# A change to a kernel

A Trainium2 kernel in Tile for eight cores. Each change is traced through the code before it is run; then its result is given, and at the end why.

## The inputs

From the reference program:

~~~python
kernel_name = 'mk_adj_ffn_d1_adj_r2_c0cf47'
_drawn_inputs = setup_float32
def setup_float32(seed: int=0):
    np.random.seed(seed)
    _w = jnp.asarray
    def _rec_inputs():
        import jax
        import jax.numpy as jnp
        _gk = jax.random.key(0)
        x = 7.22e-05 + 1 * jax.random.normal(jax.random.fold_in(_gk, 1), (64, 128, 512), jnp.float32)
        _a = jax.random.bernoulli(jax.random.fold_in(_gk, 2), 0.125, (64, 128, 128))
        _a = jnp.logical_or(_a, jnp.swapaxes(_a, -1, -2))
        _a = jnp.logical_or(_a, jnp.eye(128, dtype=bool))
        _af = _a.astype(jnp.float32)
        _af = _af * jax.random.uniform(jax.random.fold_in(_gk, 3), (64, 128, 128), jnp.float32, 0.05, 4.42607)
        adj = _af
        return (x, adj)
    x, adj = _rec_inputs()
    def _L0_gnn_setup():
        import jax, jax.numpy as jnp
        import numpy as np
        NUM_HEADS = 16
        key = jax.random.key(0)
        ks = jax.random.split(key, 7)
        B, N, D = (16, 256, 512)
        return {'x': jax.random.normal(ks[0], (B, N, D), dtype=jnp.float32), 'spatial_encoding': jax.random.normal(ks[1], (B, N, N), dtype=jnp.float32), 'edge_encoding': jax.random.normal(ks[2], (B, N, N), dtype=jnp.float32), 'Wq': jax.random.normal(ks[3], (D, D), dtype=jnp.float32) * D ** (-0.5), 'Wk': jax.random.normal(ks[4], (D, D), dtype=jnp.float32) * D ** (-0.5), 'Wv': jax.random.normal(ks[5], (D, D), dtype=jnp.float32) * D ** (-0.5), 'Wo': jax.random.normal(ks[6], (D, D), dtype=jnp.float32) * D ** (-0.5)}
    _L0_gnn_all = _L0_gnn_setup()
    _L0_gnn_in = {k: v for k, v in _L0_gnn_all.items() if k in ('Wq', 'Wk', 'Wv', 'Wo')}
    del _L0_gnn_all
    def _L0_ffn_setup():
        import jax, jax.numpy as jnp
        import numpy as np
        B, S, D, E, K = (4, 1024, 512, 8, 2)
        EPS, W_THRES, TEMP = (0.0001, 0.1, 1.0)
        key = jax.random.key(0)
        k1, k2, k3, k4, k5 = jax.random.split(key, 5)
        x = jax.random.normal(k1, (B, S, D), dtype=jnp.float32)
        gate_W = jax.random.normal(k2, (D, E), dtype=jnp.float32) * 0.02
        gate_b = jnp.zeros((E,), dtype=jnp.float32)
        expert_W = jax.random.normal(k3, (E, D, D), dtype=jnp.float32) * 0.02
        expert_b = jnp.zeros((E, D), dtype=jnp.float32)
        return {'x': x, 'gate_W': gate_W, 'gate_b': gate_b, 'expert_W': expert_W, 'expert_b': expert_b}
    _L0_ffn_all = _L0_ffn_setup()
    _L0_ffn_in = {k: v for k, v in _L0_ffn_all.items() if k in ('gate_W', 'gate_b', 'expert_W', 'expert_b')}
    del _L0_ffn_all
    return {'x': x, 'adj': adj, 'L0_gnn_Wq': _L0_gnn_in['Wq'], 'L0_gnn_Wk': _L0_gnn_in['Wk'], 'L0_gnn_Wv': _L0_gnn_in['Wv'], 'L0_gnn_Wo': _L0_gnn_in['Wo'], 'L0_ffn_gate_W': _L0_ffn_in['gate_W'], 'L0_ffn_gate_b': _L0_ffn_in['gate_b'], 'L0_ffn_expert_W': _L0_ffn_in['expert_W'], 'L0_ffn_expert_b': _L0_ffn_in['expert_b']}
def setup_float32(seed=0):
    import zlib
    import numpy as np
    out = dict(_drawn_inputs(seed))
    spreads = {'L0_ffn_gate_b': (0.0, 0.1), 'L0_ffn_expert_b': (0.0, 0.1)}
    factors = {}
    for name, (base, spread) in spreads.items():
        noise = np.random.default_rng([zlib.crc32(name.encode()), seed]).standard_normal(out[name].shape)
        drawn = base * np.exp(spread * noise) if base else spread * noise
        out[name] = jnp.asarray(drawn.astype(out[name].dtype))
    for name, factor in factors.items():
        out[name] = (out[name] * factor).astype(out[name].dtype)
    return out
def setup_inputs():
    return {k: jnp.asarray(v).astype(jnp.bfloat16) for k, v in setup_float32(0).items()}
~~~

## The kernel

This version passes the check below.

~~~python
from contextlib import nullcontext
import numpy as np
import ml_dtypes
from concourse import mybir
import concourse.bass as bass
from concourse.libnrt import (
    PhysicalAddress,
    get_dma_mask_from_physical,
    logical_to_physical_core_id,
)
BF = mybir.dt.bfloat16
F32 = mybir.dt.float32
U32 = mybir.dt.uint32
ALU = mybir.AluOpType
ACT = mybir.ActivationFunctionType
AX = mybir.AxisListType
ENG = mybir.EngineType
NB = 8
EPS = 1e-4
WTH = 0.1
def input_shard_spec():
    m = ("core_a", "core_b", "hbm")
    return {"x": (m, None, None), "adj": (m, None, None)}
def kernel(tc, ins, outs):
    nc = tc.nc
    out = outs[0]
    x, adj = ins["x"], ins["adj"]
    pid_sp = nc.sync.partition_id()
    is0 = pid_sp == 0
    bf = ml_dtypes.bfloat16
    ident_np = np.eye(128, dtype=np.float32).astype(bf)
    sel_np = np.zeros((128, 4, 128), np.float32)
    for i in range(4):
        for g in range(4):
            sel_np[32 * i + g, g, :] = 1.0
    blk_np = np.zeros((128, 32), np.float32)
    for p in range(128):
        blk_np[p, p % 32] = 2.0
    const_d = nc.inline_tensor(np.concatenate([ident_np, blk_np.astype(bf)], axis=1))
    sel_d = nc.inline_tensor(sel_np.reshape(128, 512).astype(bf))
    selc_np = np.zeros((128, 4, 128), np.float32)
    for i in range(2):
        for q in range(4):
            selc_np[36 * i + q, q, :] = 1.0
    selc_d = nc.inline_tensor(selc_np.reshape(128, 512).astype(bf))
    with (
        tc.tile_pool(name="cst", bufs=1) as cst,
        tc.tile_pool(name="sb", bufs=2) as sb,
        tc.tile_pool(name="small", bufs=2) as sm,
        tc.tile_pool(name="psS", bufs=1, space=bass.MemoryType.PSUM) as psS,
        tc.tile_pool(name="psB", bufs=1, space=bass.MemoryType.PSUM) as psB,
    ):
        const = cst.tile([128, 160], BF, name="const")
        sel_t = cst.tile([128, 512], BF, name="sel")
        xs = [cst.tile([128, 2, 512], BF, name=f"xs{p}") for p in range(4)]
        adjs = cst.tile([128, NB, 128], BF, name="adjs")
        adjR = [cst.tile([128, 4, 4, 128], BF, name=f"adjR{h}") for h in range(2)]
        adjT = [None] * NB
        adjTa = cst.tile([128, 4, 3, 128], BF, name="adjTa")
        adjTb = cst.tile([128, 4, 4, 128], BF, name="adjTb")
        adT = nc.dram_tensor("adT", [128, 896], BF)
        wraw = [cst.tile([128, 4, 512], BF, name=f"wraw{i}") for i in range(4)]
        wT = [cst.tile([128, 4, 512], BF, name=f"wT{i}") for i in range(4)]
        ew = cst.tile([128, 4, 8 * 512], BF, name="ew")
        warm = cst.tile([128, 512], BF, name="warm")
        recv = nc.dram_tensor("recv", [NB + 1, 7, 128, 512], BF)
        ebp = cst.tile([128, 512], BF, name="ebp")
        selc_t = cst.tile([128, 512], BF, name="selc")
        cbp = [cst.tile([128, 4, 32], BF, name=f"cbp{i}") for i in range(2)]
        gw = cst.tile([128, 4, 8], BF, name="gw")
        gb = cst.tile([128, 8], BF, name="gb")
        xnT = [cst.tile([128, 4, 256], BF, name=f"xnT{p}") for p in range(4)]
        QT = [cst.tile([128, 4, 256], BF, name=f"QT{p}") for p in range(4)]
        KT = [cst.tile([128, 4, 256], BF, name=f"KT{p}") for p in range(4)]
        V = [cst.tile([128, 16, 33], BF, name=f"V{b}") for b in range(NB)]
        negm = [cst.tile([128, 4, 32], BF, name=f"negm{i}") for i in range(2)]
        iota8 = cst.tile([128, 8], F32, name="iota8")
        nhalf = cst.tile([128, 2], F32, name="nhalf")
        order = ["B0", "B1", "B2", "B3"]
        held = set()
        def bank(shape=(128, 512), dt=F32, hold=False):
            t = next(q for q in order if q not in held)
            order.remove(t)
            order.append(t)
            if hold:
                held.add(t)
            return psB.tile(list(shape), dt, name=t.lower(), tag=t), t
        def release(t):
            held.discard(t)
            order.remove(t)
            order.append(t)
        ident = const[:, 0:128]
        blk = const[:, 128:160].unsqueeze(1).to_broadcast([128, 4, 32])
        sel = sel_t[:].rearrange("p (g m) -> p g m", g=4)
        selc = selc_t[:].rearrange("p (q m) -> p q m", q=4)
        W = [ins["L0_gnn_Wq"], ins["L0_gnn_Wk"], ins["L0_gnn_Wv"], ins["L0_gnn_Wo"]]
        xr = x.rearrange("(p b) n d -> p n b d", b=2)
        def wload(eng, i):
            eng.dma_start(wraw[i][:], W[i].rearrange("(c p) d -> p c d", p=128))
        nc.vector.memset(warm[:], 0.0)
        nc.gpsimd.memset(nhalf[:], -0.5)
        nc.gpsimd.memset(ebp[64:96, :], 0.0)
        wq = W[0].rearrange("(c p) d -> p c d", p=128)
        nc.sync.dma_start(xs[0][:, 0, :], xr[0][:, 0, :])
        nc.scalar.dma_start(xs[0][:, 1, :], xr[0][:, 1, :])
        nc.sync.dma_start(const[:], const_d[:, :])
        nc.sync.dma_start(wraw[0][:, 2:4, :], wq[:, 2:4, :])
        nc.scalar.dma_start(wraw[0][:, 0:2, :], wq[:, 0:2, :])
        for c in (0, 2):
            nc.sync.dma_start(wraw[1][:, c:c + 2, :],
                              W[1].rearrange("(c p) d -> p c d", p=128)[:, c:c + 2, :])
        nc.sync.dma_start(xs[1][:], xr[1])
        nc.sync.dma_start(adjs[:], adj.rearrange("b n m -> n b m"))
        wload(nc.sync, 2)
        def adj_rows(batches):
            for b in batches:
                for i in range(4):
                    nc.sync.dma_start(
                        adjR[b // 4][32 * i:32 * i + 32, :, b % 4, :],
                        adj[b].rearrange("(j r) m -> r j m", j=4))
        def late_loads():
            adj_rows(range(1, 4))
            nc.sync.dma_start(gw[:], ins["L0_ffn_gate_W"].rearrange("(c p) e -> p c e", p=128))
            nc.sync.dma_start(gb[:], ins["L0_ffn_gate_b"].rearrange("(o e) -> o e", o=1).to_broadcast([128, 8]))
            nc.sync.dma_start(selc_t[:], selc_d[:, :])
            nc.sync.dma_start(ebp[64:72, :], ins["L0_ffn_expert_b"][:, :])
            nc.sync.dma_start(xs[3][:], xr[3])
            for e in range(8):
                nc.sync.dma_start(
                    ew[:, :, e * 512:(e + 1) * 512],
                    ins["L0_ffn_expert_W"][e].rearrange("(c p) f -> p c f", p=128),
                )
            adj_rows(range(4, NB))
        nc.sync.dma_start(sel_t[:], sel_d[:, :])
        adj_rows([0])
        wload(nc.sync, 3)
        nc.sync.dma_start(xs[2][:], xr[2])
        for t in negm:
            nc.vector.memset(t[:], 0.0)
        for t in cbp:
            nc.gpsimd.memset(t[:], 0.0)
        for b in range(NB):
            nc.gpsimd.memset(V[b][:, :, 32:33], 1.0)
        nc.gpsimd.iota(iota8[:], pattern=[[1, 8]], base=0, channel_multiplier=0,
                       allow_small_or_imprecise_dtypes=True)
        with tc.collective(
            replica_groups=[list(range(8))], shared_outs=[recv[:, :, :, :]], sems=NB + 1
        ) as cc:
            def ln_stats(srcs, tag):
                n = len(srcs)
                mv = sm.tile([128, n, 2], F32, name="mv", tag="mv" + tag)
                rs = sm.tile([128, n], F32, name="rs", tag="rs" + tag)
                for q, src in enumerate(srcs):
                    st = sm.tile([128, 6], F32, name="bnst", tag="bnst" + tag)
                    nc.vector.bn_stats(st[:], src)
                    nc.vector.bn_aggr(mv[:, q, :], st[:])
                nc.gpsimd.tensor_scalar(rs[:], mv[:, :, 1], 1e-5, None, op0=ALU.add)
                nc.gpsimd.tensor_tensor(rs[:], rs[:], nhalf[:, 0:n], op=ALU.pow)
                return mv, rs
            def ln_apply(dst, src, mv, rs, q):
                nc.vector.tensor_scalar(
                    dst, src, mv[:, q, 0:1], rs[:, q:q + 1],
                    op0=ALU.subtract, op1=ALU.mult,
                )
            def transpose4(dst, src, dve=False):
                ps = bank([128, 4, 128], BF)[0]
                for k in range(4):
                    nc.tensor.transpose(ps[:, k, :], src[:, k * 128:(k + 1) * 128], ident)
                if dve:
                    nc.vector.tensor_copy(dst, ps)
                else:
                    nc.scalar.copy(dst, ps)
            def wtrans(i, hf, tag, dve):
                ps = mm_tile(tag, [128, 4, 256], BF)
                for c in range(2):
                    for kd in range(4):
                        nc.tensor.transpose(
                            ps[:, kd, c * 128:(c + 1) * 128],
                            wraw[i][:, 2 * hf + c, kd * 128:(kd + 1) * 128], ident,
                        )
                d = wT[i][:, :, hf * 256:(hf + 1) * 256]
                if dve:
                    nc.vector.tensor_copy(d, ps[:])
                else:
                    nc.scalar.copy(d, ps[:])
            def x_t(p, q, xn, tag=None, dve=None):
                ps = mm_tile(tag, [128, 4, 128], BF)
                for k in range(4):
                    nc.tensor.transpose(ps[:, k, :], xn[:, k * 128:(k + 1) * 128], ident)
                evac(xnT[p][:, :, q * 128:(q + 1) * 128], ps[:], dve)
            def ln1_stats(p):
                return ln_stats([xs[p][:, q, :] for q in range(2)], "a")
            def ln1_apply(p, l):
                tr = []
                for q in range(2):
                    xn = sb.tile([128, 512], BF, name="xn", tag="xn", bufs=4)
                    ln_apply(xn[:], xs[p][:, q, :], *l, q)
                    tr.append(lambda q=q, xn=xn: x_t(p, q, xn))
                return tr
            early = [0]
            def mm_tile(tag=None, shape=(128, 512), dt=F32):
                if tag is None:
                    return bank(shape, dt)[0]
                return psS.tile(list(shape), dt, name="mms", tag=tag)
            def evac(d, ps, dve=None, scale=1.0):
                if dve is None:
                    dve = early[0]
                if dve:
                    nc.vector.tensor_scalar(d, ps, scale, None, op0=ALU.mult)
                else:
                    nc.scalar.activation(d, ps, ACT.Copy, scale=scale)
            def proj_qk(p, i, oo, tag=None, dve=None):
                ps = mm_tile(tag)
                for q in range(2):
                    o = 2 * oo + q
                    for k in range(4):
                        nc.tensor.matmul(
                            ps[:, q * 256:(q + 1) * 256],
                            wT[i][:, k, o * 128:(o + 1) * 128],
                            xnT[p][:, k, :], start=(k == 0), stop=(k == 3),
                        )
                d = (QT, KT)[i][p][:, 2 * oo:2 * oo + 2, :]
                pr = ps[:].rearrange("p (q t) -> p q t", q=2)
                evac(d, pr, dve, 512.0 ** -0.5 if i == 0 else 1.0)
            def proj_v(b, tag=None, dve=None):
                ps = mm_tile(tag)
                p, q = divmod(b, 2)
                for k in range(4):
                    nc.tensor.matmul(
                        ps[:], xnT[p][:, k, q * 128:(q + 1) * 128], wT[2][:, k, :],
                        start=(k == 0), stop=(k == 3),
                    )
                evac(V[b][:, :, 0:32], ps[:].rearrange("p (h d) -> p h d", h=16), dve)
            def proj(p):
                r = []
                for i in range(2):
                    for oo in range(2):
                        r.append(lambda i=i, oo=oo: proj_qk(p, i, oo))
                for q in range(2):
                    r.append(lambda q=q: proj_v(2 * p + q))
                return r
            def adj_t(b, tag=None, dve=None):
                ps = mm_tile(tag)
                for j in range(4):
                    for i in range(4):
                        nc.tensor.matmul(
                            ps[32 * i:32 * i + 32, j * 128:(j + 1) * 128],
                            adjs[:, b, 32 * j:32 * j + 32], ident,
                            start=True, stop=True, tile_position=(0, 32 * i),
                            skip_group_check=True,
                        )
                adjT[b] = sb.tile([128, 4, 128], BF, name="adjT", tag="adjT", bufs=1)
                evac(adjT[b][:].rearrange("p j n -> p (j n)"), ps[:], dve)
            def adj_ts():
                ps = mm_tile(None, [128, 7, 128], BF)
                for k in range(7):
                    nc.tensor.transpose(ps[:, k, :], adjs[:, 1 + k, :], ident)
                aT = cst.tile([128, 7, 128], BF, name="aT")
                nc.scalar.copy(aT[:], ps[:])
                nc.sync.dma_start(adT[:, :], aT[:].rearrange("p b n -> p (b n)"))
                for t, b0, nb in ((adjTa, 1, 3), (adjTb, 4, 4)):
                    for i in range(4):
                        nc.sync.dma_start(
                            t[32 * i:32 * i + 32].rearrange("r j b n -> r j (b n)"),
                            adT[:, (b0 - 1) * 128:(b0 + nb - 1) * 128]
                            .rearrange("(j r) x -> r j x", j=4))
                    for k in range(nb):
                        adjT[b0 + k] = t[:, :, k, :]
            def score_mm(T, b, bias, lh, rh, nmT=None):
                p, q = divmod(b, 2)
                ts = slice(q * 128, (q + 1) * 128)
                for j in range(4):
                    for i in range(4):
                        r = slice(32 * i, 32 * i + 32)
                        nc.tensor.matmul(
                            T[i][:, :, 32 * j:32 * j + 32], bias[r, j, :], blk[r],
                            start=(j == 0), stop=True, tile_position=(32 * i, 0),
                            skip_group_check=(j > 0),
                        )
                for g in range(4):
                    for i in range(4):
                        r = slice(32 * i, 32 * i + 32)
                        nc.tensor.matmul(
                            T[i][:, g, :], lh[p][r, g, ts], rh[p][r, g, ts],
                            start=False, stop=True, tile_position=(32 * i, 0),
                            skip_group_check=True,
                        )
                if nmT is not None:
                    for g in range(4):
                        for i in range(4):
                            r = slice(32 * i, 32 * i + 32)
                            nc.tensor.matmul(
                                T[i][:, g, :], sel[r, g, :], nmT[r, :],
                                start=False, stop=True, tile_position=(32 * i, 0),
                                skip_group_check=True,
                            )
            def score_tiles(name):
                return [psS.tile([128, 4, 128], F32, name=f"{name}{i}", tag=f"S{i}")
                        for i in range(4)]
            def scores(b):
                S = score_tiles("S")
                score_mm(S, b, adjT[b], QT, KT)
                for i in range(4):
                    nc.vector.tensor_reduce(
                        negm[b % 2][:, i, 0:4], S[i][:], axis=AX.X, op=ALU.max, negate=True
                    )
            def max_t(b, dve=False):
                ps = bank([128, 128], BF)[0][:]
                nc.tensor.transpose(
                    ps, negm[b % 2][:].rearrange("p a c -> p (a c)"), ident)
                nmT = sb.tile([128, 128], BF, name="nmT", tag="nmT")
                if dve:
                    nc.vector.tensor_copy(nmT[:], ps)
                else:
                    nc.scalar.copy(nmT[:], ps)
                return nmT
            def scores_t(b, nmT):
                ST = score_tiles("ST")
                score_mm(ST, b, adjR[b // 4][:, :, b % 4, :], KT, QT, nmT)
                PT = []
                for i in range(4):
                    t = sb.tile([128, 4, 128], BF, name="PT", tag=f"PT{i}")
                    nc.scalar.activation(t[:], ST[i][:], ACT.Exp)
                    PT.append(t)
                return PT
            def pv(b, PT, hf, oN):
                nm = negm[b % 2]
                o = bank([128, 2, 4, 33])[0]
                for ii in range(2):
                    for g in range(4):
                        h = 4 * g + 2 * hf + ii
                        nc.tensor.matmul(
                            o[:, ii, g, :], PT[2 * hf + ii][:, g, :], V[b][:, h, :],
                            start=True, stop=True,
                        )
                with tc.high_priority(offset=400):
                    rr = sm.tile([128, 2, 4], F32, name="rr", tag="rr")
                    mk = sm.tile([128, 2, 4], F32, name="mk", tag="mk")
                    nc.vector.reciprocal(rr[:], o[:, :, :, 32])
                    nc.vector.scalar_tensor_tensor(
                        mk[:], o[:, :, :, 32], 128.0, nm[:, 2 * hf:2 * hf + 2, 0:4],
                        op0=ALU.not_equal, op1=ALU.logical_or,
                    )
                    nc.vector.tensor_tensor(rr[:], rr[:], mk[:], op=ALU.mult)
                    nc.vector.tensor_tensor(
                        oN[:, :, 2 * hf:2 * hf + 2, :].rearrange("p g i d -> p i g d"),
                        o[:, :, :, 0:32],
                        rr[:].unsqueeze(3).to_broadcast([128, 2, 4, 32]), op=ALU.mult,
                    )
            def out_proj(b, oT):
                ps = mm_tile()
                for k in range(4):
                    nc.tensor.matmul(ps[:], oT[:, k, :], wT[3][:, k, :],
                                     start=(k == 0), stop=(k == 3))
                with tc.high_priority(offset=400):
                    x2 = sb.tile([128, 512], BF, name="x2", tag="x2", bufs=4)
                    nc.vector.tensor_tensor(x2[:], ps[:], xs[b // 2][:, b % 2, :], op=ALU.add)
                    mv, rs = ln_stats([x2[:]], "b")
                    x2n = sb.tile([128, 512], BF, name="x2n", tag="x2n")
                    ln_apply(x2n[:], x2[:], mv, rs, 0)
                return x2, x2n
            def gate_mm(x2T):
                gp = mm_tile(None, [128, 8])[:]
                for k in range(4):
                    nc.tensor.matmul(gp, x2T[:, k, :], gw[:, k, :],
                                     start=(k == 0), stop=(k == 3))
                return gp
            def gate(b, gp):
                s = sm.tile([128, 8], F32, name="s", tag="s")
                nc.vector.tensor_tensor(s[:], gp, gb[:], op=ALU.add)
                nc.vector.tensor_scalar(s[:], s[:], EPS, None, op0=ALU.max)
                t8 = sm.tile([128, 8], F32, name="t8", tag="t8")
                i8 = sm.tile([128, 8], U32, name="i8", tag="i8")
                nc.vector.max(t8[:], s[:])
                d8 = sm.tile([128, 8], F32, name="d8", tag="d8")
                nc.vector.tensor_scalar(d8[:], t8[:], t8[:, 0:1], None, op0=ALU.subtract)
                e8 = sm.tile([128, 8], F32, name="e8", tag="e8")
                es = sm.tile([128, 1], F32, name="es", tag="es")
                nc.scalar.activation(e8[:], d8[:], ACT.Exp, accum_out=es[:])
                nc.vector.max_index(i8[:], t8[:], s[:])
                oh = sm.tile([128, 2, 8], F32, name="oh", tag="oh")
                nc.vector.tensor_tensor(
                    oh[:], iota8[:].unsqueeze(1).to_broadcast([128, 2, 8]),
                    i8[:, 0:2].unsqueeze(2).to_broadcast([128, 2, 8]), op=ALU.is_equal)
                ri = sm.tile([128, 1], F32, name="ri", tag="ri")
                nc.vector.reciprocal(ri[:], es[:])
                w2 = sm.tile([128, 2], F32, name="w2", tag="w2")
                wt = sm.tile([128, 1], F32, name="wt", tag="wt")
                nc.vector.tensor_scalar(w2[:], e8[:, 0:2], ri[:], WTH, op0=ALU.mult, op1=ALU.max)
                nc.vector.scalar_tensor_tensor(
                    wt[:], w2[:, 0:1], w2[:, 1:2], w2[:, 0:1], op0=ALU.add, op1=ALU.bypass)
                rt = sm.tile([128, 1], F32, name="rt", tag="rt")
                nc.vector.reciprocal(rt[:], wt[:])
                nc.vector.tensor_scalar(w2[:], w2[:], rt[:], 0.5, op0=ALU.mult, op1=ALU.mult)
                c1 = sm.tile([128, 8], F32, name="c1", tag="c1")
                nc.vector.tensor_scalar(c1[:], oh[:, 0, :], w2[:, 0:1], None, op0=ALU.mult)
                cb = cbp[b % 2]
                nc.vector.scalar_tensor_tensor(
                    cb[:, 0:3, 0:8], oh[:, 1:2, :].to_broadcast([128, 3, 8]), w2[:, 1:2],
                    c1[:].unsqueeze(1).to_broadcast([128, 3, 8]), op0=ALU.mult, op1=ALU.add)
                return cb
            def comb_t(cb):
                ct = bank([128, 128], BF)[0][:]
                nc.tensor.transpose(ct, cb[:].rearrange("p i e -> p (i e)"), ident)
                cT = sb.tile([128, 128], BF, name="cT", tag="cT")
                nc.scalar.copy(cT[:], ct)
                return cT
            def comb_scale(b, cT, x2T):
                last = b == NB - 1
                sums = [bank(hold=True) for _ in range(2 if last else 1)]
                for h, (ps, _) in enumerate(sums):
                    c = slice(256 * h, 256 * h + 256) if last else slice(0, 512)
                    nc.tensor.matmul(ps[:, c], cT[64:96, :], ebp[64:96, c],
                                     start=True, stop=False, tile_position=(64, 0))
                pb = [mm_tile(f"S{h}" if last or b < 2 else None) for h in range(2)]
                for q in range(4):
                    for h in range(2):
                        r = slice(32 * h, 32 * h + 32)
                        nc.tensor.matmul(
                            pb[h][:, q * 128:(q + 1) * 128], selc[r, q, :], cT[r, :],
                            start=True, stop=True, tile_position=(32 * h, 0),
                            skip_group_check=True)
                xe = []
                for h in range(2):
                    cB = sb.tile([128, 4, 128], BF, name="cB", tag="cB")
                    nc.scalar.copy(cB[:].rearrange("p e n -> p (e n)"), pb[h][:])
                    for q in range(2):
                        t = sb.tile([128, 2, 4, 128], BF, name="xe", tag=f"xe{h}{q}")
                        nc.vector.tensor_tensor(
                            t[:], x2T[:].unsqueeze(1).to_broadcast([128, 2, 4, 128]),
                            cB[:, 2 * q:2 * q + 2].unsqueeze(2).to_broadcast([128, 2, 4, 128]),
                            op=ALU.mult)
                        xe.append(t)
                return sums, xe
            def ffn(b, x2, sums, xe):
                def piece(e, c0, c1):
                    cols = slice(c0, c1)
                    ps, held_bank = sums[1 if c0 else 0]
                    for k in range(4):
                        nc.tensor.matmul(
                            ps[:, cols], xe[e // 2][:, e % 2, k, :],
                            ew[:, k, e * 512 + c0:e * 512 + c1],
                            start=False, stop=(e == 7 and k == 3))
                    if e == 7:
                        ot = sb.tile([128, 512], BF, name="ot", tag="ot", bufs=4)
                        with tc.high_priority(offset=400):
                            nc.vector.tensor_tensor(
                                ot[:, cols], ps[:, cols], x2[:, cols], op=ALU.add)
                        nc.sync.dma_start(out[b][:, cols], ot[:, cols])
                        release(held_bank)
                        send(b, ot, c0, c1)
                if b < NB - 1:
                    return [lambda e=e: piece(e, 0, 512) for e in range(8)]
                r = [lambda e=e: piece(e, 0, 256) for e in range(8)]
                r += [lambda e=e: piece(e, 256, 512) for e in range(8)]
                return r
            def slot(b, c0):
                return b + (1 if c0 else 0)
            def rank0_store(b, c0, c1):
                nc.sync.dma_start(
                    out.rearrange("(r b) n d -> b r n d", r=8)[b, 1:8, :, c0:c1],
                    recv[slot(b, c0)][:, :, c0:c1], cond=is0, cond_hint=True,
                )
            pend = []
            def send(b, ot, c0=0, c1=512):
                take = pend.pop(0) if pend else None
                for arm in tc.SwitchCoreId([ENG.Pool], n=256):
                    r = arm.logical % 8
                    base = arm.logical - r
                    node = arm.node_id_4 & 1
                    dst = logical_to_physical_core_id(base, node, trn_type="TRN2")
                    if r == 0:
                        if take is not None:
                            if not st.get("met"):
                                cc.wait_entry_barrier(synchronizes=[recv[:, :, :, :]])
                            tot = 0
                            for q in range(1, 8):
                                src = logical_to_physical_core_id(
                                    base + q, node, trn_type="TRN2")
                                tot += bin(get_dma_mask_from_physical(src, dst)).count("1")
                            cc.wait_inc(cc.sems[slot(take[0], take[1])], tot,
                                        acquire=[recv[slot(take[0], take[1])]])
                    elif ot is not None:
                        me = arm.pa.phys
                        pa = PhysicalAddress.from_phys(dst)
                        cc.remote_dma(
                            recv[slot(b, c0), r - 1][:, c0:c1], ot[:, c0:c1],
                            remote_sem=cc.sems[slot(b, c0)],
                            pid=pa.pnc, routing_id=pa.rid,
                            dma_engine_mask=get_dma_mask_from_physical(me, dst),
                        )
                if take is not None:
                    st["met"] = True
                    rank0_store(*take[:3])
                if ot is not None:
                    pend.append((b, c0, c1, st["n"]))
            st = {"n": 0}
            fill = []
            pre = []
            lag = [3]
            def F(n):
                for _ in range(n):
                    if len(fill) > lag[0]:
                        fill.pop(0)()
                        st["n"] += 0.5 if lag[0] == 0 else 1
                        if pend and st["n"] >= pend[0][3] + 3:
                            send(NB, None)
            def need(b):
                while pre and pre[0][0] <= b:
                    pre.pop(0)[1]()
            def add_pre(p, tr):
                pr = proj(p)
                if p == 1:
                    wo = [(lambda h=h: wtrans(3, h, None, h == 0)) for h in range(2)]
                    e = tr + wo + pr
                elif p == 2:
                    pre[-1:-1] = [(2 * p - 2, tr[1])]
                    pre[-3:-3] = [(2 * p - 2, tr[0])]
                    e = pr
                else:
                    pre[-1:-1] = [(2 * p - 2, t) for t in tr]
                    e = pr
                pre.extend((2 * p, f) for f in e)
            prev = None
            def gate_stage(prev, x2T):
                gp = gate_mm(x2T)
                return gate(prev[0], gp)
            def comb_part(prev, x2T, cT):
                sums, xe = comb_scale(prev[0], cT, x2T)
                fill.extend(ffn(prev[0], prev[1], sums, xe))
            def Q(n):
                for _ in range(n):
                    if pre:
                        pre.pop(0)[1]()
            with tc.manual_schedule(engines={ENG.PE}):
                wps = mm_tile("S3")
                for k in range(8):
                    nc.tensor.matmul(wps[:], warm[:, 0:128], warm[:], start=True, stop=True)
                with tc.manual_schedule(engines={ENG.DVE, ENG.Activation, ENG.Pool, ENG.SP}):
                    xn0 = []
                    lst = [ln_stats([xs[0][:, q, :]], "a") for q in range(2)]
                    for q in range(2):
                        xn = sb.tile([128, 512], BF, name="xn", tag="xn", bufs=4)
                        ln_apply(xn[:], xs[0][:, q, :], *lst[q], 0)
                        xn0.append(xn)
                    wtrans(0, 0, "S0", False)
                    x_t(0, 0, xn0[0], "S1", True)
                    wtrans(0, 1, "S2", False)
                    x_t(0, 1, xn0[1], "S3", True)
                    wtrans(1, 0, None, False)
                    proj_qk(0, 0, 0, "S1", dve=False)
                    wtrans(1, 1, None, True)
                    proj_qk(0, 0, 1, "S3", dve=True)
                    adj_t(0, None, True)
                    proj_qk(0, 1, 0, "S0", dve=False)
                    wtrans(2, 0, None, False)
                    l1 = ln_stats([xs[1][:, q, :] for q in range(2)], "a")
                    proj_qk(0, 1, 1, None, dve=True)
                    wtrans(2, 1, None, False)
                    scores(0)
                    tr1 = []
                    for q in range(2):
                        xn = sb.tile([128, 512], BF, name="xn", tag="xn", bufs=4)
                        ln_apply(xn[:], xs[1][:, q, :], *l1, q)
                        tr1.append(lambda q=q, xn=xn: x_t(1, q, xn))
                    adj_ts()
                    proj_v(0, None, False)
                    proj_v(1, None, False)
                    nmT = max_t(0, True)
                late_loads()
                add_pre(1, tr1)
                q0 = {0: (0, 4, 1, 1, 1, 1, 0, 0, 4), 1: (1, 2, 1, 1, 2, 1, 1, 0, 1),
                      2: (1, 0, 0, 0, 0, 0, 1, 0, 0), 3: (0, 0, 0, 1, 0, 0, 0, 0, 0)}
                for b in range(NB):
                    with (tc.manual_schedule(engines={ENG.DVE}) if b < 1 else nullcontext()):
                        qs = q0.get(b, (0,) * 9)
                        PT = scores_t(b, nmT)
                        early[0] = 1
                        Q(qs[0])
                        F(1)
                        if prev is not None:
                            x2T = sb.tile([128, 4, 128], BF, name="x2T", tag="x2T")
                            transpose4(x2T[:], prev[2], True)
                        F(1)
                        Q(qs[1])
                        early[0] = 0
                        if prev is not None:
                            g = gate_stage(prev, x2T)
                        Q(qs[2])
                        if b < 2:
                            l = ln1_stats(2 + b)
                        oN = sb.tile([128, 4, 4, 32], BF, name="oN", tag="oN")
                        pv(b, PT, 0, oN)
                        F(1)
                        Q(qs[3])
                        pv(b, PT, 1, oN)
                        if b < 2:
                            add_pre(2 + b, ln1_apply(2 + b, l))
                        if b + 1 < NB:
                            need(b + 1)
                            scores(b + 1)
                        F(1)
                        Q(qs[4])
                        oT = sb.tile([128, 4, 128], BF, name="oT", tag="oT")
                        transpose4(oT[:], oN[:].rearrange("p g i d -> p (g i d)"))
                        F(1)
                        Q(qs[5])
                        x2, x2n = out_proj(b, oT)
                        if prev is not None:
                            cT = comb_t(g)
                        F(1)
                        Q(qs[6])
                        if prev is not None:
                            comb_part(prev, x2T, cT)
                        F(1 if b > 1 else 0)
                        Q(qs[7])
                        if b + 1 < NB:
                            nmT = max_t(b + 1)
                        F(1 if b > 1 else 0)
                        Q(qs[8])
                    prev = (b, x2, x2n)
                x2T = sb.tile([128, 4, 128], BF, name="x2T", tag="x2T")
                lag[0] = 0
                F(2)
                transpose4(x2T[:], prev[2], True)
                F(1)
                g = gate_stage(prev, x2T)
                F(3)
                cT = comb_t(g)
                F(1)
                comb_part(prev, x2T, cT)
                F(len(fill))
            send(NB, None)
~~~

## The check

Each version is built for the chip and then run in the instruction-level simulator with its race detector on. The run must end, and the outputs must be finite and agree with the reference within bounds. A version can fail by a data race, a semaphore race, a deadlock, NaN or inf, wrong values, a read of memory that it has not written, or a refusal by the build. The simulator fills memory that was never written with NaN and refuses most reads of bytes that still belong to an earlier tile. Tile gives a tile its slot at its first write; tiles of one tag take their slots in the order in which the code first writes them, while other ready work may be reordered; a deadlock over slots is found when the kernel is built.

## Change 1, to the kernel above

~~~diff
--- before.py
+++ after.py
@@ -16,6 +16,10 @@
 AX = mybir.AxisListType
 ENG = mybir.EngineType
 NB = 8
+I32 = mybir.dt.int32
+G0, GN = 1, 4
+CAP = 4
+FIT = 2
 EPS = 1e-4
 WTH = 0.1
 def input_shard_spec():
@@ -43,6 +47,13 @@
         for q in range(4):
             selc_np[36 * i + q, q, :] = 1.0
     selc_d = nc.inline_tensor(selc_np.reshape(128, 512).astype(bf))
+    tri_d = nc.inline_tensor(np.concatenate(
+        [np.triu(np.ones((128, 128), np.float32), 1), np.ones((128, 128), np.float32)],
+        axis=1).astype(bf))
+    cf_d = nc.inline_tensor(
+        np.tile((128.0 * CAP * np.arange(8)).astype(np.float32), (128, 1)))
+    xd = nc.dram_tensor("xd", [8 * CAP * 128, 512], BF)
+    yd = nc.dram_tensor("yd", [8 * CAP * 128, 512], BF)
     with (
         tc.tile_pool(name="cst", bufs=1) as cst,
         tc.tile_pool(name="sb", bufs=2) as sb,
@@ -63,6 +74,13 @@
         wT = [cst.tile([128, 4, 512], BF, name=f"wT{i}") for i in range(4)]
         ew = cst.tile([128, 4, 8 * 512], BF, name="ew")
         warm = cst.tile([128, 512], BF, name="warm")
+        tri = cst.tile([128, 256], BF, name="tri")
+        reg0 = cst.tile([128, 8], F32, name="reg0")
+        cum = [cst.tile([128, 8], BF, name=f"cum{i}") for i in range(GN)]
+        w2s = cst.tile([128, GN, 2], F32, name="w2s")
+        pos = cst.tile([128, GN, 2], U32, name="pos")
+        flag = cst.tile([128, 1], I32, name="flag")
+        xb = [cst.tile([128, 512], F32, name=f"xb{i}") for i in range(GN)]
         recv = nc.dram_tensor("recv", [NB + 1, 7, 128, 512], BF)
         ebp = cst.tile([128, 512], BF, name="ebp")
         selc_t = cst.tile([128, 512], BF, name="selc")
@@ -125,11 +143,17 @@
             nc.sync.dma_start(selc_t[:], selc_d[:, :])
             nc.sync.dma_start(ebp[64:72, :], ins["L0_ffn_expert_b"][:, :])
             nc.sync.dma_start(xs[3][:], xr[3])
+            nc.sync.dma_start(tri[:], tri_d[:, :])
+            nc.sync.dma_start(reg0[:], cf_d[:, :])
             for e in range(8):
                 nc.sync.dma_start(
                     ew[:, :, e * 512:(e + 1) * 512],
                     ins["L0_ffn_expert_W"][e].rearrange("(c p) f -> p c f", p=128),
                 )
+            for h in range(2):
+                nc.sync.dma_start(
+                    xd.rearrange("(h a p) d -> h p a d", h=2, p=128)[h],
+                    warm[:].unsqueeze(1).to_broadcast([128, 4 * CAP, 512]))
             adj_rows(range(4, NB))
         nc.sync.dma_start(sel_t[:], sel_d[:, :])
         adj_rows([0])
@@ -398,7 +422,112 @@
                 nc.vector.scalar_tensor_tensor(
                     cb[:, 0:3, 0:8], oh[:, 1:2, :].to_broadcast([128, 3, 8]), w2[:, 1:2],
                     c1[:].unsqueeze(1).to_broadcast([128, 3, 8]), op0=ALU.mult, op1=ALU.add)
-                return cb
+                return cb, oh, w2
+            scat = []
+            def route(b, cb, oh, w2, x2n, x2, cT):
+                i = b - G0
+                ohs = sm.tile([128, 8], BF, name="ohs", tag="ohs")
+                nc.vector.tensor_tensor(ohs[:], oh[:, 0, :], oh[:, 1, :], op=ALU.add)
+                nc.gpsimd.tensor_copy(w2s[:, i], w2[:])
+                pp = mm_tile(None, [128, 8])[:]
+                nc.tensor.matmul(pp, tri[:, 0:128], ohs[:], start=True, stop=(i == 0))
+                if i > 0:
+                    nc.tensor.matmul(pp, tri[:, 128:256], cum[i - 1][:], start=False, stop=True)
+                    nc.vector.tensor_tensor(cum[i][:], cum[i - 1][:], ohs[:], op=ALU.add)
+                else:
+                    nc.vector.tensor_copy(cum[i][:], ohs[:])
+                pf = sm.tile([128, 8], F32, name="pf", tag="pf")
+                nc.vector.tensor_tensor(pf[:], pp, reg0[:], op=ALU.add)
+                pm = sm.tile([128, 2, 8], F32, name="pm", tag="pm")
+                nc.vector.tensor_tensor(
+                    pm[:], oh[:], pf[:].unsqueeze(1).to_broadcast([128, 2, 8]), op=ALU.mult)
+                pk = sm.tile([128, 2], F32, name="pk", tag="pk")
+                nc.vector.tensor_reduce(pk[:], pm[:], axis=AX.X, op=ALU.add)
+                nc.vector.tensor_copy(pos[:, i, :], pk[:])
+                for j in range(2):
+                    d = nc.gpsimd.indirect_dma_start(
+                        out=xd[:, :],
+                        out_offset=bass.IndirectOffsetOnAxis(ap=pos[:, i, j:j + 1], axis=0),
+                        in_=x2n[:], in_offset=None,
+                    )
+                    for q in scat:
+                        tc.declare_no_dep(d.ins, q.ins, reason="distinct rows")
+                    scat.append(d)
+                ps = bank()[0]
+                nc.tensor.matmul(ps[:], cT[64:96, :], ebp[64:96, :],
+                                 start=True, stop=True, tile_position=(64, 0))
+                nc.vector.tensor_tensor(xb[i][:], ps[:], x2[:], op=ALU.add)
+            def spill_flag():
+                tot = mm_tile(None, [128, 8])[:]
+                nc.tensor.matmul(tot, tri[:, 128:256], cum[GN - 1][:], start=True, stop=True)
+                mx = sm.tile([128, 1], F32, name="mx", tag="mx")
+                nc.vector.tensor_reduce(mx[:], tot, axis=AX.X, op=ALU.max)
+                nc.vector.tensor_scalar(flag[:], mx[:], 128.0 * FIT, None, op0=ALU.is_gt)
+            xdr = xd.rearrange("(e c p) d -> p e c d", c=CAP, p=128)
+            ydr = yd.rearrange("(e c p) d -> p e c d", c=CAP, p=128)
+            def tile_load(e, c):
+                g = sb.tile([128, 512], BF, name="xg", tag="xg", bufs=6)
+                d = nc.sync.dma_start(g[:], xdr[:, e, c, :])
+                for q in scat:
+                    tc.add_manual_dep(
+                        d.ins, q.ins.name,
+                        mybir.DependencyInfo(mybir.DependencyClass.Sync,
+                                             mybir.DependencyReason.DATA),
+                        reason="rows placed")
+                return g
+            def tile_tr(g):
+                t = sb.tile([128, 4, 128], BF, name="xgT", tag="xgT", bufs=3)
+                transpose4(t[:], g)
+                return t
+            def tile_mm(e, c, gT):
+                ps = bank()[0]
+                for k in range(4):
+                    nc.tensor.matmul(ps[:], gT[:, k, :], ew[:, k, e * 512:(e + 1) * 512],
+                                     start=(k == 0), stop=(k == 3))
+                y = sb.tile([128, 512], BF, name="y", tag="y", bufs=4)
+                nc.scalar.copy(y[:], ps[:])
+                nc.sync.dma_start(ydr[:, e, c, :], y[:])
+            def spill():
+                r = nc.values_load(flag[0:1, 0:1], min_val=0, max_val=1,
+                                   engines=[ENG.PE, ENG.Activation, ENG.SP])
+                with tc.If(r > 0):
+                    for e in range(8):
+                        for c in range(FIT, CAP):
+                            tile_mm(e, c, tile_tr(tile_load(e, c)))
+            def tile_pieces():
+                T = [(e, c) for e in range(8) for c in range(FIT)]
+                g, gT = {}, {}
+                def piece(n):
+                    if n == 0:
+                        for m in range(4):
+                            g[m] = tile_load(*T[m])
+                        gT[0] = tile_tr(g[0])
+                    if n + 4 < len(T):
+                        g[n + 4] = tile_load(*T[n + 4])
+                    if n + 1 < len(T):
+                        gT[n + 1] = tile_tr(g[n + 1])
+                    tile_mm(*T[n], gT[n])
+                r = [lambda n=n: piece(n) for n in range(len(T))]
+                r.insert(8, spill)
+                return r
+            def collect(b):
+                i = b - G0
+                g = []
+                for j in range(2):
+                    t = sb.tile([128, 512], BF, name="yg", tag=f"yg{j}", bufs=2)
+                    nc.gpsimd.indirect_dma_start(
+                        out=t[:], out_offset=None, in_=yd[:, :],
+                        in_offset=bass.IndirectOffsetOnAxis(ap=pos[:, i, j:j + 1], axis=0),
+                    )
+                    g.append(t)
+                xf = sb.tile([128, 512], F32, name="xf", tag="xf", bufs=1)
+                nc.vector.scalar_tensor_tensor(
+                    xf[:], g[0][:], w2s[:, i, 0:1], xb[i][:], op0=ALU.mult, op1=ALU.add)
+                ot = sb.tile([128, 512], BF, name="ot", tag="ot", bufs=4)
+                nc.vector.scalar_tensor_tensor(
+                    ot[:], g[1][:], w2s[:, i, 1:2], xf[:], op0=ALU.mult, op1=ALU.add)
+                nc.sync.dma_start(out[b], ot[:])
+                send(b, ot)
             def comb_t(cb):
                 ct = bank([128, 128], BF)[0][:]
                 nc.tensor.transpose(ct, cb[:].rearrange("p i e -> p (i e)"), ident)
@@ -525,7 +654,15 @@
             def gate_stage(prev, x2T):
                 gp = gate_mm(x2T)
                 return gate(prev[0], gp)
-            def comb_part(prev, x2T, cT):
+            def comb_part(prev, x2T, cT, g):
+                b = prev[0]
+                if G0 <= b < G0 + GN:
+                    route(b, *g, prev[2], prev[1], cT)
+                    if b == G0 + GN - 1:
+                        spill_flag()
+                        fill.extend(tile_pieces())
+                        fill.extend((lambda q=q: collect(q)) for q in range(G0, G0 + GN))
+                    return
                 sums, xe = comb_scale(prev[0], cT, x2T)
                 fill.extend(ffn(prev[0], prev[1], sums, xe))
             def Q(n):
@@ -607,11 +744,11 @@
                         Q(qs[5])
                         x2, x2n = out_proj(b, oT)
                         if prev is not None:
-                            cT = comb_t(g)
+                            cT = comb_t(g[0])
                         F(1)
                         Q(qs[6])
                         if prev is not None:
-                            comb_part(prev, x2T, cT)
+                            comb_part(prev, x2T, cT, g)
                         F(1 if b > 1 else 0)
                         Q(qs[7])
                         if b + 1 < NB:
@@ -626,8 +763,8 @@
                 F(1)
                 g = gate_stage(prev, x2T)
                 F(3)
-                cT = comb_t(g)
+                cT = comb_t(g[0])
                 F(1)
-                comb_part(prev, x2T, cT)
+                comb_part(prev, x2T, cT, g)
                 F(len(fill))
             send(NB, None)
~~~

### Trace

1. Hunks in order.
 - Constants: `G0, GN = 1, 4`, `CAP = 4`, `FIT = 2`.
 - DRAM: `tri_d`, `cf_d`, and `xd`, `yd` of 4096 x 512 BF.
 - `cst` tiles: `tri`, `reg0`, `cum`, `w2s`, `pos`, `flag`, `xb`.
 - `late_loads`: loads of `tri` and `reg0`, and two zero fills of `xd`.
 - `gate` returns `cb, oh, w2`.
 - New functions: `route`, `spill_flag`, tile load/transpose/matmul, a conditional `spill`, `collect`. New tags: `xg` 6, `xgT` 3, `y` 4, `yg0/1` 2, `xf` 1, and five small ones.
 - `comb_part` sends batches 1 to 4 to `route` and queues 17 pieces and 4 collects after batch 4. Callers pass `g` and `g[0]`.

2. SBUF bytes per partition.
 - Old `cst`: const 320, sel 1024, xs 8192, adjs 2048, adjR 8192, adjTa 3072, adjTb 4096, wraw 16384, wT 16384, ew 32768, warm, ebp and selc 3072, cbp 512, gw and gb 96, xnT, QT and KT 24576, V 8448, negm 512, iota8 and nhalf 64, aT 1792. Sum 131552.
 - New `cst`: 512 + 32 + 128 + 96 + 8192 = 8960.
 - `sb` old: xn 4096, adjT 1024, nmT 512, PT 8192, oN, oT, x2T, x2n and cB 10240, x2 4096, cT 512, xe 16384, ot 4096: 49152. New: 6144 + 3072 + 4096 + 4096 + 2048 = 19456.
 - `small`: 25 tags, two of 64 bytes, doubled: 1728.
 - Total 210848, against about 208 KiB = 212992 usable in the Trainium skill's SBUF page. It fits, with about 2,000 bytes spare.

3. Positions. Is every row index in bounds and unique? `tri[:, 0:128]` is strictly upper, so `pp[m, e]` counts earlier tokens k < m. The second matmul adds the column totals of `cum[i - 1]`. `reg0` adds 512·e. Four batches give at most 512 rows for an expert if a token names two different experts, so the index stays below 4096. `cum` values are at most 4 and exact in BF; the sums are F32. `pk` is copied to U32 exactly. If a token named one expert twice, both its rows would coincide with the same data, so values would still agree.

4. Values. `tile_mm` uses `ew` for expert e over rows of `x2n`, as `x2T` did before. `xb` is `x2` plus the `cT[64:96]`/`ebp` bias product, and `collect` adds `w2s[.,0]*yg0 + w2s[.,1]*yg1`. `w2` is final, after the 0.5 factor, and `cb` is built from the same values. Only the bf16 rounding of `y` is new, which is small.

5. DRAM order. The fill covers h = 2, a = 16, p = 128, all 4096 rows, from `warm`, zeroed at the start. Is a load ordered after all scatters? The scatters declare no dependency on each other, but `for q in scat: tc.add_manual_dep(d.ins, q.ins.name` gives every load a Sync edge to all eight, and `scat` is full when the pieces run. The first scatter overwrites the fill and takes the tracked order; the later ones come from the same Pool queue behind that wait. How the removed edges affect the tracker's record of the fill is not printed.

6. Unwritten rows. With no expert above 256 rows, `pos` is below 512·e + 256, exactly tiles c = 0, 1, which are always stored. Above 256, `flag` is 1 and `spill` stores c = 2, 3. The flag covers the maximum over experts from `cum[GN - 1]`. Gathers read only named rows. Row padding in `xd` is zero, so no NaN reaches PE.

7. The conditional. Its body uses SP (load, store), PE (transpose, matmul) and Activation (`transpose4` without `dve`, `nc.scalar.copy`). `values_load` names those three. Nothing in the body falls to DVE or Pool.

8. Fill schedule, lag 3.
 - Trip 1 adds 8 pieces of batch 0. Trip 2 pops 5, leaving e = 5, 6, 7. Trips 2 to 4 add nothing, so those three stay.
 - Trip 5 adds 21 to 24, pops two, 22 remain. Trip 6 pops six (e = 7 first, then tile pieces 0 to 4), leaving 16; batch 5 makes 24; two more pop.
 - Trip 7 pops six, among them `spill`, leaving 16; batch 6 makes 24; 22 remain.
 - Tail: F(2) finishes the tiles, F(1) and F(3) the four collects, F(1) pops batch 5's e = 0.

9. Banks. Batch 0 holds one until trip 6. At the tail batches 5 and 6 hold two and `comb_scale(7)` takes the other two. Does any `bank()` follow? `pb` uses `S0`/`S1` because `last` is true, and the remaining pieces use `sums`. None follows, so `next(...)` never runs dry.

10. `xe`, two slots per tag: batches 5 and 6 fill them when batch 7's are written. The DVE writes wait for batch 5's pieces, which precede batch 7's in PE order, and `comb_scale(7)`'s PE matmuls do not read `xe`. So there is no cycle.

11. `x2`, four slots: `x2` of batch 0 is last read in piece e = 7, now in trip 6, while `x2` of batch 4 is the fifth, written in trip 4. PE transposes batch 4's `x2n` in trip 5, before e = 7. A strict rotation would close a cycle here. Slots, however, come from a free pool, and `x2` of batches 1 and 2 is last read by `nc.vector.tensor_tensor(xb[i][:], ps[:], x2[:], op=ALU.add)` in trips 2 and 3. A freed slot exists, so the cycle does not form.

12. Other slots. `x2n`, two: batch 3's waits for batch 1's scatter, already issued. `xg`: at most five live in a piece, four at `spill`. `xgT`: two live. `y` and `ot` drain through DMAs.

13. Sends. Fill order keeps batches 0 to 7 in order, each with its own `slot` (batch 7 with two, one for each half), and ranks 1 to 7 send each once (batch 7 once for each half). The per-slot counts are unchanged.

14. Operands. `flag` is I32 from `is_gt`, scalars are F32 `[128, 1]`, Pool touches no PSUM, and casts on sync DMAs are absent. Each VectorE instruction has at most one PSUM input.

15. Weighing. No certain fault was found. The riskiest places are the unordered scatters, closed by distinct rows and by the manual edges on every load, and the fifth `x2`, closed by the free pool. The remaining doubt lies in the SBUF margin, the slot policy and the conditional. The forecast is a pass.

Verdict before the run: it passes the check (chance of passing: 66 in 100).

### Result

The version deadlocked.

~~~text
concourse.bass_interp.DeadlockException: Deadlock detected!
Tile xg_2815 (needed by I-2814, BassTileConditionalBlock from kernel.py::493) is waiting for a slot of tag 'xg' (without tag= or offset=, a tile's tag is its name) of pool 'sb' (bufs=6); only 3 of that tag's slots are held (by xg_2680, xg_2701, xg_2778), but this control-flow block can't start until as many are free as its body uses.
If the tiles on a line above must be live at the same time, raise bufs= for their tag or give some of them another tag.
Core 0, ins I-3088, InstMatmult from kernel.py::389 deadlocked waiting for instruction I-2814, BassTileConditionalBlock from kernel.py::493 to start in instruction I-3088
Core 0, ins I-3088, InstMatmult from kernel.py::389 deadlocked waiting for instruction I-3063, InstMatmult from kernel.py::485 to start in instruction I-3088
Core 0, ins I-3089, InstMatmult from kernel.py::389 deadlocked waiting for instruction I-3088, InstMatmult from kernel.py::389 to start in instruction I-3089
Core 0, ins I-3089, InstMatmult from kernel.py::389 deadlocked waiting for instruction I-3063, InstMatmult from kernel.py::485 to start in instruction I-3089
Core 0, ins I-3090, InstMatmult from kernel.py::389 deadlocked waiting for instruction I-3089, InstMatmult from kernel.py::389 to start in instruction I-3090
Core 0, ins I-3093, InstTensorTensor from kernel.py::394 deadlocked waiting for instruction I-3091, InstMatmult from kernel.py::389 to complete in instruction I-3093
Core 0, ins I-3093, InstTensorTensor from kernel.py::394 deadlocked waiting for instruction I-3063, InstMat
~~~

## Trying a fix

The message says that the conditional block from kernel.py::493 cannot start: tag `xg` has 6 slots, `xg_2680`, `xg_2701` and `xg_2778` hold 3, and its body needs more than the rest. `r.insert(8, spill)` sets it off. Piece n loads tile n + 4 and transposes tile n + 1, so after piece 7 tiles 9, 10 and 11 are loaded but unread, likely those three. Their transposes follow `spill` in PE's manual order, yet the block awaits their slots. The body makes 16 `xg` tiles, so it likely claims all 6 slots. `xgT` repeats the slip: `gT[8]` holds one of 3. A repair can start the block with no prefetched tile pending. Appending `spill` after piece 15 does that for both tags.

~~~diff
--- before.py
+++ after.py
@@ -509,5 +509,5 @@
                     tile_mm(*T[n], gT[n])
                 r = [lambda n=n: piece(n) for n in range(len(T))]
-                r.insert(8, spill)
+                r.append(spill)
                 return r
             def collect(b):
~~~

After piece 15 no `xg` or `xgT` tile has a reader left, and the collects still follow `spill`. The count stays at 17, so the tail's F(2) runs piece 15 and `spill`. Batches 5 and 6 then hold two banks, leaving the body two, enough for one transpose and one product. The new risk is that tighter bank supply; the conditional's manual edges are also untested at run time. A pass is more likely than not. Chance of passing: 75 in 100.

The patched version passed the check.

The run confirms that with `spill` last the block gets its slots; the patched version was not run on a chip. The patch cures the fault for the check. It gives up the block's place ahead of pieces 8 to 15, though the four collects still follow it. Separate tags for the body's tiles are another place to mend. The result does not say whether the body ran, and the `xgT` conflict was not tested alone.

## Why change 1 failed

The deciding rule comes from the message: the block "can't start until as many are free as its body uses". The body is scheduled as one unit, so a tile whose last reader follows it in PE's order, fixed by `tc.manual_schedule(engines={ENG.PE})`, keeps its slot until the block has run, and the block cannot start if its body needs that slot. Before the change the kernel had no `tc.If` and no `xg` or `xgT` tiles, so nothing prefetched stood across such a block.

On a chip. The build stops while the instructions are being ordered, so no program exists and nothing reaches a chip.

The trace in hindsight. Step 12 went wrong: "`xg`: at most five live in a piece, four at `spill`." It compared live tiles with the tag's slots as if the body's tiles could rotate through the remainder, and never added the body's own demand. The count itself is three, because piece 7 already transposes `g[8]`. The next clause, "`xgT`: two live", has the same gap.

Step 7 checked only which engines the body uses, and step 15 listed "the slot policy and the conditional" as doubts without joining them. The fill schedule in step 8 recounts correctly, and the patched version keeps its 17 pieces.

To carry over. When a conditional block is inserted into a software pipeline, count for each tag the slots its body uses against those still held by tiles read only after it on a fixed-order engine; a tag shared with prefetched tiles can close a cycle.
